# A change to a kernel

A Trainium2 kernel in Tile for eight cores. Each change is traced through the code before it is run; then its result is given, and at the end why.

## The reference

~~~python
import numpy as np
import jax
import jax.numpy as jnp
def _softmax(x, axis=-1):
    return jax.nn.softmax(x, axis=axis)
def _gelu(x):
    return jax.nn.gelu(x, approximate=True)
def _silu(x):
    return jax.nn.silu(x)
def _sigmoid(x):
    return jax.nn.sigmoid(x)
def _layernorm(x, axis=-1, eps=1e-05):
    m = jnp.mean(x, axis=axis, keepdims=True)
    v = jnp.var(x, axis=axis, keepdims=True)
    return (x - m) / jnp.sqrt(v + eps)
def _scatter_add(tgt, idx, src, axis=0):
    return tgt.at[idx].add(src)
def _segment_sum(src, seg, n):
    return jax.ops.segment_sum(src, seg, n)
kernel_name = 'mk_macaron_d1_jaxref_r8_9f22a4'
def setup_float32(seed: int=0):
    np.random.seed(seed)
    _w = jnp.asarray
    def _L0_attn_setup():
        import jax, jax.numpy as jnp
        import numpy as np
        N_HEAD = 32
        ROPE_BASE = 10000.0
        def _rope_cos_sin(T, n_elem, dtype):
            theta = 1.0 / ROPE_BASE ** (jnp.arange(0, n_elem, 2, dtype=dtype) / n_elem)
            seq_idx = jnp.arange(T, dtype=dtype)
            idx_theta = jnp.outer(seq_idx, theta)
            idx_theta2 = jnp.concatenate([idx_theta, idx_theta], axis=-1)
            return (jnp.cos(idx_theta2), jnp.sin(idx_theta2))
        def _apply_rope(x, cos, sin):
            d2 = x.shape[-1] // 2
            rot = jnp.concatenate([-x[..., d2:], x[..., :d2]], axis=-1)
            return x * cos + rot * sin
        key = jax.random.key(0)
        k1, k2, k3, k4 = jax.random.split(key, 4)
        B, T, C = (1, 256, 512)
        s_in = 1.0 / np.sqrt(C)
        return {'x': jax.random.normal(k1, (B, T, C), jnp.float32), 'w_attn': jax.random.normal(k2, (3 * C, C), jnp.float32) * s_in, 'w_proj': jax.random.normal(k3, (C, C), jnp.float32) * s_in, 'adapter_wte': jax.random.normal(k4, (10, C), jnp.float32), 'gating': jnp.ones((1,), jnp.float32)}
    _L0_attn_in = _L0_attn_setup()
    def _L0_ffn_setup():
        import jax, jax.numpy as jnp
        import numpy as np
        HIDDEN = 512
        INTER = 1376
        def _ternary_quantize(w):
            scale = jnp.mean(jnp.abs(w))
            return jnp.clip(jnp.round(w / scale), -1.0, 1.0) * scale
        key = jax.random.key(0)
        kx, kg, ku, kd = jax.random.split(key, 4)
        x = jax.random.normal(kx, (2, 256, HIDDEN), dtype=jnp.float32)
        w_gate = _ternary_quantize(jax.random.normal(kg, (INTER, HIDDEN), dtype=jnp.float32) * 0.02)
        w_up = _ternary_quantize(jax.random.normal(ku, (INTER, HIDDEN), dtype=jnp.float32) * 0.02)
        w_down = _ternary_quantize(jax.random.normal(kd, (HIDDEN, INTER), dtype=jnp.float32) * 0.02)
        return {'x': x, 'w_gate': w_gate, 'w_up': w_up, 'w_down': w_down}
    _L0_ffn_in = _L0_ffn_setup()
    _d = {'L0_attn_x': _L0_attn_in['x'], 'L0_attn_w_attn': _L0_attn_in['w_attn'], 'L0_attn_w_proj': _L0_attn_in['w_proj'], 'L0_attn_adapter_wte': _L0_attn_in['adapter_wte'], 'L0_attn_gating': _L0_attn_in['gating'], 'L0_ffn_w_gate': _L0_ffn_in['w_gate'], 'L0_ffn_w_up': _L0_ffn_in['w_up'], 'L0_ffn_w_down': _L0_ffn_in['w_down']}
    _x0 = _d['L0_attn_x']
    _d['L0_attn_x'] = jax.random.normal(jax.random.fold_in(jax.random.key(0), 1), (4, 512, 512), dtype=_x0.dtype)
    del _x0
    return _d
def reference_float32(L0_attn_x, L0_attn_w_attn, L0_attn_w_proj, L0_attn_adapter_wte, L0_attn_gating, L0_ffn_w_gate, L0_ffn_w_up, L0_ffn_w_down):
    def _L0_attn_ref(x, w_attn, w_proj, adapter_wte, gating):
        import jax, jax.numpy as jnp
        import numpy as np
        N_HEAD = 32
        ROPE_BASE = 10000.0
        def _rope_cos_sin(T, n_elem, dtype):
            theta = 1.0 / ROPE_BASE ** (jnp.arange(0, n_elem, 2, dtype=dtype) / n_elem)
            seq_idx = jnp.arange(T, dtype=dtype)
            idx_theta = jnp.outer(seq_idx, theta)
            idx_theta2 = jnp.concatenate([idx_theta, idx_theta], axis=-1)
            return (jnp.cos(idx_theta2), jnp.sin(idx_theta2))
        def _apply_rope(x, cos, sin):
            d2 = x.shape[-1] // 2
            rot = jnp.concatenate([-x[..., d2:], x[..., :d2]], axis=-1)
            return x * cos + rot * sin
        B, T, C = x.shape
        H = N_HEAD
        hd = C // H
        qkv = jnp.einsum('btc,oc->bto', x, w_attn)
        q, k, v = jnp.split(qkv, 3, axis=-1)
        q = q.reshape(B, T, H, hd).transpose(0, 2, 1, 3)
        k = k.reshape(B, T, H, hd).transpose(0, 2, 1, 3)
        v = v.reshape(B, T, H, hd).transpose(0, 2, 1, 3)
        cos, sin = _rope_cos_sin(T, hd, x.dtype)
        q = _apply_rope(q, cos, sin)
        k = _apply_rope(k, cos, sin)
        scores = jnp.einsum('bhqd,bhkd->bhqk', q, k) / jnp.sqrt(jnp.asarray(hd, x.dtype))
        causal = jnp.tril(jnp.ones((T, T), bool))
        scores = jnp.where(causal, scores, jnp.asarray(-jnp.inf, x.dtype))
        attn = jax.nn.softmax(scores, axis=-1)
        y = jnp.einsum('bhqk,bhkd->bhqd', attn, v)
        aT = adapter_wte.shape[0]
        prefix = adapter_wte[None]
        aqkv = jnp.einsum('btc,oc->bto', prefix, w_attn)
        _, ak, av = jnp.split(aqkv, 3, axis=-1)
        ak = ak.reshape(1, aT, H, hd).transpose(0, 2, 1, 3)
        av = av.reshape(1, aT, H, hd).transpose(0, 2, 1, 3)
        ascores = jnp.einsum('bhqd,xhkd->bhqk', q, ak) / jnp.sqrt(jnp.asarray(C, x.dtype))
        ascores = gating[0] * jax.nn.softmax(ascores.astype(jnp.float32), axis=-1).astype(q.dtype)
        y = y + jnp.einsum('bhqk,xhkd->bhqd', ascores, av)
        y = y.transpose(0, 2, 1, 3).reshape(B, T, C)
        return jnp.einsum('btc,oc->bto', y, w_proj)
    def _L0_ffn_ref(x, w_gate, w_up, w_down):
        import jax, jax.numpy as jnp
        import numpy as np
        HIDDEN = 512
        INTER = 1376
        def _ternary_quantize(w):
            scale = jnp.mean(jnp.abs(w))
            return jnp.clip(jnp.round(w / scale), -1.0, 1.0) * scale
        xf = x.astype(jnp.float32) / 128.0
        gate = jnp.einsum('bsh,ih->bsi', xf, w_gate)
        up = jnp.einsum('bsh,ih->bsi', xf, w_up)
        inter = jax.nn.silu(gate) * up
        inter_q = jnp.trunc(jnp.clip(inter * 128.0, -128.0, 127.0)).astype(jnp.int8)
        down = jnp.einsum('bsi,hi->bsh', inter_q.astype(jnp.float32), w_down)
        out = jnp.trunc(jnp.clip(down * 128.0, -128.0, 127.0)).astype(jnp.int8)
        return out
    x = L0_attn_x
    x = x + 0.5 * _L0_ffn_ref(_layernorm(x, axis=-1), L0_ffn_w_gate, L0_ffn_w_up, L0_ffn_w_down)
    x = x + _L0_attn_ref(_layernorm(x, axis=-1), L0_attn_w_attn, L0_attn_w_proj, L0_attn_adapter_wte, L0_attn_gating)
    x = x + 0.5 * _L0_ffn_ref(_layernorm(x, axis=-1), L0_ffn_w_gate, L0_ffn_w_up, L0_ffn_w_down)
    return x
_drawn_inputs = setup_float32
def setup_float32(seed=0):
    import zlib
    import numpy as np
    out = dict(_drawn_inputs(seed))
    spreads = {}
    factors = {}
    for name, (base, spread) in spreads.items():
        noise = np.random.default_rng([zlib.crc32(name.encode()), seed]).standard_normal(out[name].shape)
        drawn = base * np.exp(spread * noise) if base else spread * noise
        out[name] = jnp.asarray(drawn.astype(out[name].dtype))
    for name, factor in factors.items():
        out[name] = (out[name] * factor).astype(out[name].dtype)
    return out
def setup_inputs():
    return {k: jnp.asarray(v).astype(jnp.bfloat16) for k, v in setup_float32(0).items()}
def reference(**inputs):
    out = reference_float32(**{k: v.astype(jnp.float32) for k, v in inputs.items()})
    return jax.tree.map(lambda v: v.astype(jnp.bfloat16), out)
~~~

## The kernel

This version passes the check below.

~~~python
import numpy as np
import ml_dtypes
import concourse.bass as bass
import concourse.tile as tile
from concourse import mybir
from concourse.libnrt import (
    PhysicalAddress,
    get_dma_mask_from_physical,
    logical_to_physical_core_id,
)
BF = mybir.dt.bfloat16
F32 = mybir.dt.float32
I8 = mybir.dt.int8
ALU = mybir.AluOpType
AF = mybir.ActivationFunctionType
AX = mybir.AxisListType
LIMIT = 16.0 * 64.0**2
HF = 0.5 - 2.0**-17
I_TILES = [i * 128 for i in range(8)] + [992, 1120, 1248]
def input_shard_spec():
    return {"L0_attn_x": (("core_a", "core_b"), None, None)}
def _consts():
    ident = np.eye(128)
    r = np.arange(128)
    rot = r[:, None] == (r[None, :] ^ 8)
    mav = (r[:, None] // 16) == (r[None, :] // 16)
    tri = r[None, :] >= r[:, None]
    sel = np.zeros((128, 128))
    for a in range(10):
        sel[a, a::16] = 1
    par = np.stack([(r // 16) % 2 == 0, (r // 16) % 2 == 1], 1)
    ones = np.zeros((128, 2, 32))
    ones[:, 0, 0:16] = 1
    ones[:, 1, 16:32] = 1
    theta = 1.0 / 10000.0 ** (np.arange(0, 16, 2, dtype=np.float32) / np.float32(16))
    ang = np.outer(np.arange(512, dtype=np.float32), theta.astype(np.float32)).astype(np.float32)
    ang = np.concatenate([ang, ang], -1)
    cos, sin = np.cos(ang).T, np.sin(ang).T
    sgn = np.where(np.arange(16) < 8, -1.0, 1.0)[:, None]
    low = np.where(r[None, :] <= r[:, None], 3e38, -3e38)
    blk = r[:, None] // 16 == np.arange(32)[None, :]
    parts = [
        ident, rot, np.tile(cos, (8, 1)), np.tile(sin * sgn, (8, 1)), mav, tri, sel, par, ones.reshape(128, 64), low, blk
    ]
    names = ["ident", "rot", "cos", "sin", "mav", "tri", "sel", "par", "ones", "low", "blk"]
    offs, o = {}, 0
    for n, p in zip(names, parts):
        offs[n] = (o, o + p.shape[1])
        o += p.shape[1]
    return np.concatenate([p.astype(np.float32) for p in parts], 1).astype(ml_dtypes.bfloat16), offs
def kernel(tc, ins, outs):
    nc = tc.nc
    x, w_attn, w_proj = ins["L0_attn_x"], ins["L0_attn_w_attn"], ins["L0_attn_w_proj"]
    adapter, gating = ins["L0_attn_adapter_wte"], ins["L0_attn_gating"]
    w_gate, w_up, w_down = ins["L0_ffn_w_gate"], ins["L0_ffn_w_up"], ins["L0_ffn_w_down"]
    out = outs[0]
    cdata, coff = _consts()
    cdram = nc.inline_tensor(cdata, name="cdata")
    from contextlib import ExitStack
    with ExitStack() as es:
        P = es.enter_context(tc.sbuf_pool(name="persist", bufs=1))
        W = es.enter_context(tc.sbuf_pool(name="work", bufs=2))
        PR = es.enter_context(tc.sbuf_pool(name="probs", bufs=8))
        ordered = {
            mybir.EngineType.PE,
            mybir.EngineType.Activation,
            mybir.EngineType.DVE,
            mybir.EngineType.Pool,
            mybir.EngineType.SP,
        }
        pT = es.enter_context(tc.psum_pool(name="pT", bufs=2))
        pS = es.enter_context(tc.psum_pool(name="pS", bufs=2))
        pC = es.enter_context(tc.psum_pool(name="pC", bufs=2))
        def T(shape, dt=BF, name=None):
            return P.tile(shape, dt, name=name)
        xn_in = [T([128, 2, 4, 128], name=f"xn_in{p}") for p in range(2)]
        y_in = [T([128, 2, 2, 128], name=f"y_in{p}") for p in range(2)]
        every = [T([128, 8, 512], name=f"every{p}") for p in range(2)]
        part1 = ExitStack()
        part1.enter_context(tc.manual_schedule(engines=ordered))
        consts = T([128, cdata.shape[1]], name="consts")
        cid = coff["rot"][0]
        def C(n, rows=128):
            a, b = coff[n]
            return consts[0:rows, a:b]
        ident = C("ident")
        wrm = T([128, 512], name="wrm")
        nc.vector.memset(wrm[:], 0.0)
        neghalf = T([128, 1], F32, name="neghalf")
        nc.vector.memset(neghalf[:], -0.5)
        euler = T([128, 1], F32, name="euler")
        nc.vector.memset(euler[:], 2.718281828459045)
        onesf = T([128, 128], name="onesf")
        nc.vector.memset(onesf[:], 1.0)
        nhf = T([128, 1], F32, name="nhf")
        nc.vector.memset(nhf[:], -HF)
        dummy = T([1, 1], F32, name="dummy")
        ha = nc.scalar.partition_id() % 2
        xt = T([128, 2, 512], name="xt")
        for p in range(2):
            nc.scalar.dma_start(out=xt[:, p, :], in_=x[0, bass.ds(ha * 128 + p * 256, 128), :])
        nc.scalar.dma_start(out=consts[:, 0:cid], in_=cdram[:, 0:cid])
        nc.scalar.activation(out=dummy[:], in_=neghalf[0:1, :], func=AF.Silu)
        wgT = T([128, 4, 1376], name="wgT")
        wuT = T([128, 4, 1376], name="wuT")
        wdT = T([128, 11, 512], name="wdT")
        def load_gu(i0, i1):
            for w, t in ((w_gate, wgT), (w_up, wuT)):
                nc.sync.dma_start_transpose(out=t[:, :, i0:i1], in_=w[i0:i1, :])
        def load_d(a, n):
            i0 = I_TILES[a]
            nc.sync.dma_start_transpose(out=wdT[:, a : a + n, :], in_=w_down[:, i0 : i0 + n * 128])
        load_gu(0, 256)
        load_gu(256, 512)
        load_gu(512, 1024)
        load_d(0, 4)
        load_gu(1024, 1376)
        load_d(4, 4)
        load_d(8, 3)
        hs = nc.sync.partition_id() % 2
        waT = T([128, 3, 4, 256], name="waT")
        wvT = waT[:, 2]
        for w in (1, 0, 2):
            nc.sync.dma_start_transpose(out=waT[:, w], in_=w_attn[bass.ds(hs * 256 + w * 512, 256), :])
        nc.sync.dma_start(out=consts[:, cid:], in_=cdram[:, cid:])
        ad = T([10, 512], name="ad")
        nc.sync.dma_start(out=ad[:], in_=adapter[:, :])
        gt = T([128, 1], name="gt")
        nc.sync.dma_start(out=gt[:], in_=gating.rearrange("(a b) -> a b", a=1).broadcast_to([128, 1]))
        wp = T([128, 4, 512], name="wp")
        nc.sync.dma_start(out=wp[:], in_=w_proj.rearrange("(b p) c -> p b c", p=128))
        def layernorm_T(src, dst, src2=None, evac=nc.vector.tensor_copy):
            st = W.tile([128, 6], F32, name="st")
            mv = W.tile([128, 2], F32, name="mv")
            rs = W.tile([128, 1], F32, name="rs")
            xn = W.tile([128, 512], BF, name="xn")
            nc.vector.bn_stats(out=st[:], in_=src)
            nc.vector.bn_aggr(out=mv[:], in_=st[:])
            nc.vector.tensor_scalar(rs[:], mv[:, 1:2], 1e-5, None, op0=ALU.add)
            nc.gpsimd.tensor_tensor(out=rs[:], in0=rs[:], in1=neghalf[:], op=ALU.pow)
            yield
            nc.vector.tensor_scalar(xn[:], src if src2 is None else src2, mv[:, 0:1], rs[:], op0=ALU.subtract, op1=ALU.mult)
            ps = pT.tile([128, 4, 128], BF, name="ptx", tag="pT")
            for k in range(4):
                nc.tensor.transpose(ps[:, k, :], xn[:, k * 128 : k * 128 + 128], ident)
            yield
            evac(out=dst, in_=ps[:])
        def run(*gens):
            gens = list(gens)
            while gens:
                for g in list(gens):
                    if next(g, StopIteration) is StopIteration:
                        gens.remove(g)
        def ffn_mm(its, xnT, nt, pool, cols=None):
            ps = pool.tile([128, len(its), 2, nt], F32, name="gu", tag="pS" if pool is pS else "pT")
            for c in cols or (slice(0, nt),):
                for a, it in enumerate(its):
                    i0 = I_TILES[it]
                    for w, wt in enumerate((wgT, wuT)):
                        for k in range(4):
                            nc.tensor.matmul(
                                ps[:, a, w, c],
                                lhsT=wt[:, k, i0 : i0 + 128],
                                rhs=xnT(k, c),
                                start=k == 0,
                                stop=k == 3,
                            )
            return ps
        def ffn_act(ps, its, nt):
            q = len(its)
            shp = [128, q, nt]
            nm = f"{q * nt}"
            s = W.tile(shp, F32, name="silu", tag="silu" + nm)
            v = W.tile(shp, F32, name="vv", tag="vv" + nm)
            c = W.tile(shp, F32, name="clip", tag="clip" + nm)
            w8 = W.tile(shp, I8, name="w8", tag="w8" + nm)
            g, u = ps[:, :, 0, :], ps[:, :, 1, :]
            nc.scalar.activation(out=s[:], in_=g, func=AF.Silu, scale=1.0 / 128)
            nc.vector.tensor_tensor(out=v[:], in0=s[:], in1=u, op=ALU.mult)
            nc.vector.tensor_scalar(c[:], v[:], -HF, 0.0, op0=ALU.add, op1=ALU.max)
            nc.vector.scalar_tensor_tensor(out=w8[:], in0=v[:], scalar=HF, in1=c[:], op0=ALU.add, op1=ALU.min)
            return w8
        def ffn_body(groups, mm, nt, iq, down):
            w8s = []
            for i in range(len(groups) + 2):
                if i < len(groups):
                    w8s.append(ffn_act(mm(i), groups[i], nt))
                if 1 <= i <= len(groups):
                    its = groups[i - 1]
                    nc.scalar.mul(out=iq[:, its[0] : its[0] + len(its), :], in_=w8s[i - 1][:], mul=128.0)
                if i >= 2:
                    down(groups[i - 2])
                yield
        def ffn_out(ps, resid, dst, half=None, n=512):
            c = W.tile([128, n], F32, name="clip2", tag=f"clip2{n}")
            w8 = W.tile([128, n], I8, name="w82", tag=f"w82{n}")
            nc.scalar.activation(out=c[:], in_=ps, func=AF.Relu, bias=nhf[:], scale=1.0)
            nc.vector.scalar_tensor_tensor(out=w8[:], in0=ps, scalar=HF, in1=c[:], op0=ALU.add, op1=ALU.min)
            yield
            nc.vector.scalar_tensor_tensor(out=dst, in0=w8[:], scalar=0.5, in1=resid, op0=ALU.mult, op1=ALU.add)
            if half is not None:
                yield
                nc.scalar.mul(out=half, in_=w8[:], mul=0.5)
        IT_PAIRS = [[0, 1], [2, 3], [4, 5], [6, 7], [8, 9], [10]]
        warm = pS.tile([128, 512], F32, name="warm", tag="pS")
        for i in range(12):
            nc.tensor.matmul(warm[:], lhsT=wrm[:, 0:128], rhs=wrm[:], start=True, stop=True)
        xnT1 = T([128, 4, 2, 128], name="xnT1")
        run(*[layernorm_T(xt[:, p, :], xnT1[:, :, p, :]) for p in range(2)])
        nc.gpsimd.memset(every[0][:].bitcast(F32), 0.0)
        nc.gpsimd.memset(every[1][:].bitcast(F32), 0.0)
        vz = T([128, 4, 8, 96], name="vz")
        nc.gpsimd.memset(vz[:].bitcast(F32), 0.0)
        pa = [T([128, 32, 16], name=f"pa{p}") for p in range(2)]
        for p in range(2):
            nc.gpsimd.memset(pa[p][:].bitcast(F32), 0.0)
        nc.gpsimd.memset(wdT[0:32, 8, :], 0.0)
        iq1 = [T([128, 11, 128], name=f"iq1{t}") for t in range(2)]
        x1 = T([128, 2, 512], F32, name="x1")
        acc = [pC.tile([128, 512], F32, name=f"down{t}", tag="pC") for t in range(2)]
        w8s, pools = {}, [0]
        def M(t, i):
            pools[0] += 1
            pool = pS if pools[0] % 2 else pT
            w8s[t, i] = ffn_mm(IT_PAIRS[i], lambda k, c: xnT1[:, k, t, c], 128, pool)
        def A(t, i):
            w8s[t, i] = ffn_act(w8s[t, i], IT_PAIRS[i], 128)
        def U(t, i):
            M(t, i)
            A(t, i)
        def V(t, i):
            its = IT_PAIRS[i]
            nc.scalar.mul(out=iq1[t][:, its[0] : its[0] + len(its), :], in_=w8s.pop((t, i))[:], mul=128.0)
        def D(t, *pairs):
            for i in pairs:
                for it in IT_PAIRS[i]:
                    nc.tensor.matmul(
                        acc[t][:], lhsT=iq1[t][:, it, :], rhs=wdT[:, it, :], start=it == 0, stop=it == 10
                    )
        U(0, 0), U(0, 1), V(0, 0), U(1, 0), V(0, 1), U(1, 1), V(1, 0), U(0, 2), V(1, 1), U(0, 3), V(0, 2)
        D(0, 0, 1), U(1, 2), V(0, 3), U(0, 4), V(1, 2), U(0, 5), V(0, 4), U(1, 3), V(0, 5)
        D(0, 2, 3), U(1, 4), V(1, 3), D(0, 4, 5)
        def me(arm):
            lg = arm.logical
            base = lg - lg % 8
            phys = lambda r: logical_to_physical_core_id(base + r, arm.node_id_4, trn_type="TRN2")
            return lg % 8, phys
        def masks(ps, pds):
            taken, res = 0, []
            per = 16 // len(pds)
            for pd in pds:
                free = get_dma_mask_from_physical(ps, pd) & ~taken
                mine = [e for e in range(16) if free >> e & 1][:per]
                assert len(mine) == per, (ps, pd, free)
                m = sum(1 << e for e in mine)
                taken |= m
                res.append(m)
            return res
        def transfer(src, dst, pd, mask, sem):
            pa = PhysicalAddress.from_phys(pd)
            return bass.RemoteDMATransfer(
                dma_engine_mask=mask,
                srcs=[src],
                dsts=[bass.Dst(dst, rid=pa.rid, pnc=pa.pnc, write_sem=sem)],
            )
        def pair_send(parts, sem, acquire):
            for arm in tc.SwitchCoreId([mybir.EngineType.Pool], n=128):
                rank, phys = me(arm)
                h = rank % 2
                ps = phys(rank)
                members = [rank - h, rank - h + 1]
                ms = masks(ps, [phys(m) for m in members])
                trs = []
                for dh, (m, mask) in enumerate(zip(members, ms)):
                    src, dst = parts(h, dh)
                    trs.append(transfer(src, dst, phys(m), mask, sem.sem))
                cc.remote_dma_fused(trs)
            cc.wait_inc(sem, 16, acquire=[acquire])
        xnT2 = [T([128, 4, 128], name=f"xnT2{p}") for p in range(2)]
        wpT = T([128, 4, 512], name="wpT")
        def wp_T():
            for k2 in range(2):
                ps = pT.tile([128, 2, 4, 128], BF, name="ptw", tag="pT")
                for k in range(2):
                    for b in range(4):
                        kk = 2 * k2 + k
                        nc.tensor.transpose(ps[:, k, b, :], wp[:, b, kk * 128 : kk * 128 + 128], ident)
                nc.scalar.copy(out=wpT[:, 2 * k2 : 2 * k2 + 2, :], in_=ps[:].rearrange("p k b o -> p k (b o)"))
                yield
        def send_xn(p):
            pair_send(lambda h, dh: (xnT2[p][:], xn_in[p][:, h]), cc.sems[p], xn_in[p][:])
        half1 = T([128, 2, 512], name="half1")
        out0, out1 = (ffn_out(acc[p][:], xt[:, p, :], x1[:, p, :], half1[:, p, :] if p else None) for p in range(2))
        ln0 = layernorm_T(x1[:, 0, :], xnT2[0][:])
        ln1 = layernorm_T(x1[:, 1, :], xnT2[1][:], None, nc.scalar.copy)
        adT = T([128, 4, 10], name="adT")
        akb = T([128, 2, 8, 16], name="akb")
        av = T([10, 256], name="av")
        avb = T([128, 2, 128], name="avb")
        def adapter_kv():
            ps = pT.tile([128, 4, 16], BF, name="ptad", tag="pT")
            for kc in range(4):
                nc.tensor.transpose(ps[:, kc, 0:10], ad[:, kc * 128 : kc * 128 + 128], ident[0:10, 0:10])
            nc.vector.tensor_copy(out=adT[:], in_=ps[:, :, 0:10])
            yield
            psk = pT.tile([128, 2, 10], F32, name="psk", tag="pT")
            for c in range(2):
                for kc in range(4):
                    nc.tensor.matmul(
                        psk[:, c, :],
                        lhsT=waT[:, 1, kc, c * 128 : c * 128 + 128],
                        rhs=adT[:, kc, :],
                        start=kc == 0,
                        stop=kc == 3,
                    )
            nc.vector.memset(akb[:], 0.0)
            for c in range(2):
                nc.vector.tensor_tensor(
                    out=akb[:, c, :, 0:10],
                    in0=psk[:, c, :].unsqueeze(1).broadcast_to([128, 8, 10]),
                    in1=C("mav").rearrange("p (h a) -> p h a", h=8)[:, :, 0:10],
                    op=ALU.mult,
                )
            yield
            psv = pT.tile([128, 256], F32, name="psv", tag="pT")
            for kc in range(4):
                nc.tensor.matmul(psv[0:10], lhsT=adT[:, kc, :], rhs=wvT[:, kc], start=kc == 0, stop=kc == 3)
            nc.vector.tensor_scalar(av[:], psv[0:10], gt[0:10], None, op0=ALU.mult)
            yield
            psv2 = pT.tile([128, 2, 128], F32, name="psv2", tag="pT")
            nc.tensor.matmul(psv2[:], lhsT=C("sel", 10), rhs=av[:], start=True, stop=True)
            nc.vector.tensor_tensor(
                out=avb[:], in0=psv2[:], in1=C("mav").unsqueeze(1).broadcast_to([128, 2, 128]), op=ALU.mult
            )
            yield
        q8 = T([128, 2, 512], name="q8")
        kz = T([128, 2, 2, 512], name="kz")
        parf = T([128, 2], F32, name="parf")
        sqs = T([128, 2, 2, 512], name="sqs")
        ones = C("ones").rearrange("p (a b) -> p a b", a=2)
        tri = C("tri")
        yT = [T([128, 2, 2, 128], name=f"yT{p}") for p in range(2)]
        paT = [T([128, 2, 256], name=f"paT{p}") for p in range(2)]
        def vproj(p):
            xi = xn_in[p]
            for b in range(2):
                ps = pT.tile([128, 8, 2, 16], F32, name="psv_", tag="pT")
                for kc in range(4):
                    nc.tensor.matmul(ps[:], lhsT=xi[:, b, kc, :], rhs=wvT[:, kc], start=kc == 0, stop=kc == 3)
                dst = vz[:, 2 * p + b].rearrange("p a (e y) -> p a e y", e=2)
                nc.scalar.copy(out=dst[:, :, :, 0:16], in_=ps[:])
                yield
        def qk(p, w):
            xi = xn_in[p]
            tok = slice(p * 256, p * 256 + 256)
            ps = pT.tile([128, 2, 256], F32, name="psqk", tag="pT")
            for c in range(2):
                for kc in range(4):
                    nc.tensor.matmul(
                        ps[:, c, :],
                        lhsT=waT[:, w, kc, c * 128 : c * 128 + 128],
                        rhs=xi[:, :, kc, :],
                        start=kc == 0,
                        stop=kc == 3,
                    )
            raw = W.tile([128, 2, 256], BF, name="raw")
            nc.scalar.copy(out=raw[:], in_=ps[:])
            if p:
                nc.gpsimd.tensor_tensor(out=sqs[:, 1 - w, :, tok], in0=raw[:], in1=raw[:], op=ALU.mult)
            else:
                nc.scalar.activation(out=sqs[:, 1 - w, :, tok], in_=raw[:], func=AF.Square)
            yield
            ps2 = pT.tile([128, 2, 256], F32, name="psrot", tag="pT")
            nc.tensor.matmul(ps2[:], lhsT=C("rot"), rhs=raw[:], start=True, stop=True)
            t1 = W.tile([128, 2, 256], BF, name="t1")
            t2 = W.tile([128, 2, 256], BF, name="t2")
            cos, sin = (C(n)[:, tok].unsqueeze(1).broadcast_to([128, 2, 256]) for n in ("cos", "sin"))
            (nc.vector if w or p else nc.gpsimd).tensor_tensor(out=t1[:], in0=raw[:], in1=cos, op=ALU.mult)
            yield
            nc.vector.tensor_tensor(out=t2[:], in0=ps2[:], in1=sin, op=ALU.mult)
            if w == 0:
                nc.vector.tensor_tensor(out=q8[:, :, tok], in0=t1[:], in1=t2[:], op=ALU.add)
            else:
                nc.vector.tensor_tensor(out=t1[:], in0=t1[:], in1=t2[:], op=ALU.add)
                nc.vector.tensor_scalar(kz[:, :, 0, tok], t1[:], C("par")[:, 0:1], None, op0=ALU.mult)
                if p:
                    nc.vector.tensor_scalar(kz[:, :, 1, tok], t1[:], C("par")[:, 1:2], None, op0=ALU.mult)
                else:
                    nc.scalar.activation(out=kz[:, :, 1, tok], in_=t1[:], func=AF.Copy, scale=parf[:, 1:2])
            yield
        def adapter_attn(p):
            ps = pT.tile([128, 2, 16, 16], F32, name="psas", tag="pT")
            for b in range(2):
                for c in range(2):
                    nc.tensor.matmul(
                        ps[:, b, 8 * c : 8 * c + 8, :],
                        lhsT=q8[:, c, (2 * p + b) * 128 : (2 * p + b + 1) * 128],
                        rhs=akb[:, c],
                        start=True,
                        stop=True,
                    )
            s = ps[:].rearrange("p b h a -> p (b h) a")[:, :, 0:10]
            mx = W.tile([128, 32], F32, name="amx")
            e = W.tile([128, 32, 10], F32, name="aexp")
            nc.vector.tensor_reduce(out=mx[:], in_=s, axis=AX.X, op=ALU.max)
            nc.vector.tensor_tensor(
                out=e[:], in0=s, in1=mx[:].unsqueeze(2).broadcast_to([128, 32, 10]), op=ALU.subtract
            )
            yield
            nc.scalar.activation(out=e[:], in_=e[:], func=AF.Exp, scale=512.0**-0.5)
            sm = W.tile([128, 32], F32, name="asum")
            yield
            nc.vector.tensor_reduce(out=sm[:], in_=e[:], axis=AX.X, op=ALU.add)
            nc.vector.reciprocal(out=sm[:], in_=sm[:])
            nc.vector.tensor_tensor(
                out=pa[p][:, :, 0:10], in0=e[:], in1=sm[:].unsqueeze(2).broadcast_to([128, 32, 10]), op=ALU.mult
            )
            yield
            pst = pT.tile([128, 2, 2, 128], BF, name="ptpa", tag="pT")
            for b in range(2):
                for c in range(2):
                    nc.tensor.transpose(
                        pst[:, c, b, :],
                        pa[p][:, b * 16 + c * 8 : b * 16 + c * 8 + 8, :].rearrange("p h a -> p (h a)"),
                        ident,
                    )
            nc.vector.tensor_copy(out=paT[p][:], in_=pst[:].rearrange("p c b q -> p c (b q)"))
            yield
        ssm = T([64, 2, 2], F32, name="ssm")
        flag = T([1, 1], mybir.dt.int32, name="flag")
        esc = T([128, 2], F32, name="esc")
        guard = {}
        ssq = {}
        def bounds_mm(p):
            ps = pT.tile([64, 2, 256], F32, name="ssq", tag="pT")
            for w in range(2):
                for c in range(2):
                    nc.tensor.matmul(
                        ps[32 * c : 32 * c + 32, w, :],
                        lhsT=C("blk"),
                        rhs=sqs[:, w, c, p * 256 : p * 256 + 256],
                        start=True,
                        stop=True,
                        tile_position=(0, 32 * c),
                    )
            ssq[p] = ps
        def bounds_max(p):
            nc.vector.tensor_reduce(out=ssm[:, p, :], in_=ssq[p][:], axis=AX.X, op=ALU.max)
        def decide(p):
            b2 = W.tile([64, 2], F32, name="b2")
            ok = W.tile([64, 1], BF, name="ok")
            if p:
                nc.vector.tensor_tensor(out=b2[:], in0=ssm[:, 0, :], in1=ssm[:, 1, :], op=ALU.max)
            bb = b2 if p else ssm[:, 0, :]
            nc.vector.tensor_scalar(ok[:], bb[:, 0:1], bb[:, 1:2], LIMIT, op0=ALU.mult, op1=ALU.is_le)
            ps = pT.tile([128, 1], F32, name="cnt", tag="pT")
            nc.tensor.matmul(ps[:], lhsT=onesf[0:64, :], rhs=ok[:], start=True, stop=True)
            nc.vector.tensor_scalar(esc[:, p : p + 1], ps[:], 63.5, 0.25, op0=ALU.is_gt, op1=ALU.mult)
            if p:
                nc.vector.tensor_scalar(flag[:], ps[0:1], 63.5, None, op0=ALU.is_lt)
        def load_flag():
            guard["rv"] = nc.values_load(
                flag[:],
                engines=(mybir.EngineType.Pool, mybir.EngineType.PE, mybir.EngineType.DVE),
                min_val=0,
                max_val=1,
                skip_runtime_bounds_check_because="a comparison",
            )
        def exact(p):
            with tc.If(guard["rv"] > 0):
                accs = pC.tile([128, 4, 128], F32, name="accx", tag="pC")
                for b in range(2):
                    for c in range(2):
                        nk = (2 * p + b + 1) * 128
                        q0 = (2 * p + b) * 128
                        acc = accs[:, 2 * b + c, :]
                        for hd in range(8):
                            m, hi = hd // 2, hd % 2
                            rows = slice(32 * m, 32 * m + 32)
                            ps = pS.tile([128, 512], F32, name="sx", tag="pS")
                            nc.tensor.matmul(
                                ps[:, 0:nk],
                                lhsT=q8[rows, c, q0 : q0 + 128],
                                rhs=kz[rows, c, hi, 0:nk],
                                start=True,
                                stop=True,
                                tile_position=(32 * m, 0),
                            )
                            nc.vector.tensor_tensor(
                                out=ps[:, nk - 128 : nk], in0=ps[:, nk - 128 : nk], in1=C("low"), op=ALU.min
                            )
                            mx = W.tile([128, 1], F32, name="mxx")
                            z = W.tile([128, 1], F32, name="zx")
                            ex = W.tile([128, 512], F32, name="ex", tag="clip2512")
                            pr = W.tile([128, 512], BF, name="prx", tag="xn")
                            nc.vector.tensor_reduce(out=mx[:], in_=ps[:, 0:nk], axis=AX.X, op=ALU.max)
                            nc.vector.tensor_scalar(
                                ex[:, 0:nk], ps[:, 0:nk], mx[:], 0.25, op0=ALU.subtract, op1=ALU.mult
                            )
                            nc.gpsimd.tensor_tensor(
                                out=ex[:, 0:nk], in0=euler[:].broadcast_to([128, nk]), in1=ex[:, 0:nk], op=ALU.pow
                            )
                            nc.vector.tensor_reduce(out=z[:], in_=ex[:, 0:nk], axis=AX.X, op=ALU.add)
                            nc.vector.reciprocal(out=z[:], in_=z[:])
                            nc.vector.tensor_scalar(pr[:, 0:nk], ex[:, 0:nk], z[:], None, op0=ALU.mult)
                            pt = pT.tile([128, 4, 128], BF, name="ptxx", tag="pT")
                            for kb in range(nk // 128):
                                nc.tensor.transpose(pt[:, kb, :], pr[:, kb * 128 : kb * 128 + 128], ident)
                            prT = W.tile([128, 4, 128], BF, name="prT", tag="raw")
                            nc.vector.tensor_copy(out=prT[:, 0 : nk // 128], in_=pt[:, 0 : nk // 128])
                            for kb in range(nk // 128):
                                nc.tensor.matmul(
                                    acc[32 * m : 32 * m + 32, :],
                                    lhsT=vz[:, kb, 4 * c + m, 32 * hi : 32 * hi + 32],
                                    rhs=prT[:, kb, :],
                                    start=hi == 0 and kb == 0,
                                    stop=hi == 1 and kb == nk // 128 - 1,
                                    tile_position=(0, 32 * m),
                                    skip_group_check=True,
                                )
                        ax = W.tile([128, 128], F32, name="ax")
                        nc.vector.tensor_copy(out=ax[:], in_=acc)
                        ya = pT.tile([128, 128], F32, name="yax", tag="pT")
                        nc.tensor.matmul(
                            ya[:], lhsT=avb[:, c, :], rhs=paT[p][:, c, b * 128 : b * 128 + 128], start=True, stop=True
                        )
                        nc.vector.tensor_tensor(out=yT[p][:, b, c, :], in0=ax[:], in1=ya[:], op=ALU.add)
        def scores(p, c, u, un):
            e = u // 2
            tot = un[-1][3] + un[-1][2]
            ps = pS.tile([128, 2, 512], F32, name="sc", tag="pS")
            if p:
                nc.tensor.matmul(ps[:, 0, 0:256], lhsT=wrm[:, 0:128], rhs=wrm[:, 0:256], start=True, stop=True)
            for kb, qs, n, off in un:
                for hi in range(2):
                    m = 2 * (u % 2) + hi
                    rows = slice(32 * m, 32 * m + 32)
                    nc.tensor.matmul(
                        ps[:, hi, off : off + n],
                        lhsT=kz[rows, c, e, kb * 128 : kb * 128 + 128],
                        rhs=q8[rows, c, 256 * p + qs : 256 * p + qs + n],
                        start=True,
                        stop=True,
                        tile_position=(32 * m, 0),
                    )
            pr = PR.tile([128, 2, 512], BF, name="pr")
            nc.scalar.activation(out=pr[:, :, 0:tot], in_=ps[:, :, 0:tot], func=AF.Exp, scale=esc[:, p : p + 1])
            return pr
        def mask(p, un, pr):
            if un[0][0] == 2 * p:
                d = pr[:].rearrange("p h (b x) -> p h b x", x=256)[:, :, :, 0:128]
                nc.vector.tensor_tensor(
                    out=d, in0=d, in1=tri.unsqueeze(1).unsqueeze(1).broadcast_to([128, 2, 2, 128]), op=ALU.mult
                )
        def pv(p, c, un, e, prs, nz):
            nkb = 2 * p + 2
            for kb, qs, n, off in un:
                for z in range(2):
                    first = kb == 0 and e == 0 and z == 0
                    for m in range(4):
                        nc.tensor.matmul(
                            nz[32 * m : 32 * m + 32, z, qs : qs + n],
                            lhsT=ones[:, e, :] if z else vz[:, kb, 4 * c + m, 32 * e : 32 * e + 32],
                            rhs=prs[m // 2][:, m % 2, off : off + n],
                            start=first,
                            stop=kb == nkb - 1 and e == 1,
                            tile_position=(0, 32 * m),
                            skip_group_check=True,
                        )
        rzs = {}
        def norm(p, c):
            nz = nzs[p, c]
            rz = W.tile([128, 256], F32, name="rz")
            nc.scalar.activation(out=rz[:], in_=nz[:, 1, :], func=AF.Ln)
            last = nc.scalar.activation(out=rz[:], in_=rz[:], func=AF.Exp, scale=-1.0)
            nc.vector.tensor_tensor(out=rz[:], in0=nz[:, 0, :], in1=rz[:], op=ALU.mult)
            rzs[p, c] = rz
            return last
        def addy(p, c):
            ya = pT.tile([128, 256], F32, name="ya", tag="pT")
            nc.tensor.matmul(ya[:], lhsT=avb[:, c, :], rhs=paT[p][:, c, :], start=True, stop=True)
            nc.vector.tensor_tensor(
                out=yT[p][:, :, c, :],
                in0=rzs[p, c][:].rearrange("p (b q) -> p b q", b=2),
                in1=ya[:].rearrange("p (b q) -> p b q", b=2),
                op=ALU.add,
            )
        SHAPES = [
            [[(0, 0, 256, 0), (1, 128, 128, 256)]],
            [[(0, 0, 256, 0), (1, 0, 256, 256)], [(2, 0, 256, 0), (3, 128, 128, 256)]],
        ]
        batches = [(p, c, un, e) for p in range(2) for c in range(2) for un in SHAPES[p] for e in range(2)]
        nzs = {}
        def attention(plan):
            def flush(late):
                (p, c, un, e), prs = late
                if (p, c) not in nzs:
                    nzs[p, c] = pC.tile([128, 2, 256], F32, name="nz", tag="pC")
                pv(p, c, un, e, prs, nzs[p, c])
            late, open_ = None, None
            for b, (p, c, un, e) in enumerate(batches):
                prs = []
                for m in range(2):
                    prs.append(scores(p, c, 2 * e + m, un))
                    for f in plan.pop(2 * b + m, ()):
                        f()
                    if open_:
                        mask(*open_)
                    open_ = p, un, prs[-1]
                if late:
                    flush(late)
                late = (p, c, un, e), prs
            mask(*open_)
            flush(late)
            assert not plan, plan
        def send_y(p):
            pair_send(lambda h, dh: (yT[p][:, dh], y_in[p][:, h]), cc.sems[2 + p], y_in[p][:])
        x2 = T([128, 2, 512], F32, name="x2")
        fin = T([128, 2, 512], name="fin")
        xnT3 = [T([128, 4, 128], name=f"xnT3{p}") for p in range(2)]
        def proj(p, pj, start):
            for kc in range(4):
                nc.tensor.matmul(
                    pj[:],
                    lhsT=y_in[p][:, kc // 2, kc % 2, :],
                    rhs=wpT[:, kc, :],
                    start=start and kc == 0,
                    stop=kc == 3,
                )
        def proj_ln0():
            pj = pT.tile([128, 512], F32, name="pj", tag="pT")
            proj(0, pj, True)
            nc.vector.tensor_tensor(out=x2[:, 0, :], in0=pj[:], in1=x1[:, 0, :], op=ALU.add)
            yield from layernorm_T(x2[:, 0, :], xnT3[0][:])
        def proj_ln1():
            pj = pC.tile([128, 512], F32, name="pj", tag="pC")
            nc.tensor.matmul(pj[:], lhsT=ident, rhs=xt[:, 1, :], start=True, stop=False)
            nc.tensor.matmul(pj[:], lhsT=ident, rhs=half1[:, 1, :], start=False, stop=False)
            yield
            proj(1, pj, False)
            nc.scalar.copy(out=x2[:, 1, :], in_=pj[:])
            yield from layernorm_T(pj[:], xnT3[1][:], x2[:, 1, :])
        def ffn2(p):
            iq2 = W.tile([128, 11, 128], BF, name="iq2")
            ac = pC.tile([128, 512], F32, name="dn2", tag="pC")
            def down(its):
                for it in its:
                    nc.tensor.matmul(ac[:], lhsT=iq2[:, it, :], rhs=wdT[:, it, :], start=it == 0, stop=it == 10)
            yield from ffn_body(
                IT_PAIRS,
                lambda i: ffn_mm(IT_PAIRS[i], lambda k, c: xnT3[p][:, k, c], 128, pT if i % 2 else pS),
                128,
                iq2,
                down,
            )
            yield from ffn_out(ac[:], x2[:, p, :], fin[:, p, :])
        def gather(p):
            for arm in tc.SwitchCoreId([mybir.EngineType.Pool], n=128):
                rank, phys = me(arm)
                if rank != 0:
                    ps, pd = phys(rank), phys(0)
                    cc.remote_dma_fused(
                        [transfer(fin[:, p, :], every[p][:, rank], pd, get_dma_mask_from_physical(ps, pd), cc.sems[4 + p].sem)]
                    )
                else:
                    n_eng = sum(bin(get_dma_mask_from_physical(phys(r), phys(0))).count("1") for r in range(1, 8))
                    cc.wait_inc(cc.sems[4 + p], n_eng, acquire=[every[p][:]])
            nc.sync.dma_start(out=out[0, 256 * p : 256 * p + 128, :], in_=fin[:, p, :])
            for r in range(1, 8):
                t0 = 256 * p + (r % 2) * 128
                nc.sync.dma_start(out=out[r // 2, t0 : t0 + 128, :], in_=every[p][:, r, :])
        def chain(*gs):
            for g in gs:
                yield from g
        akv, a0, a1 = adapter_kv(), adapter_attn(0), adapter_attn(1)
        q0, q1, k0, k1, v0, v1 = qk(0, 0), qk(1, 0), qk(0, 1), qk(1, 1), vproj(0), vproj(1)
        l0, l1 = proj_ln0(), proj_ln1()
        def st(*gs):
            return [lambda g=g: next(g, None) for g in gs]
        def dense(n):
            ps = pS.tile([128, 512], F32, name="warm", tag="pS")
            for _ in range(n):
                nc.tensor.matmul(ps[:], lhsT=wrm[:, 0:128], rhs=wrm[:], start=True, stop=True)
        wpt = wp_T()
        next(out0)
        M(1, 5)
        D(1, 0, 1)
        V(1, 4)
        run(out0)
        next(ln0)
        cc = es.enter_context(
            tc.collective(
                replica_groups=[list(range(8))],
                shared_outs=[t[:] for t in (*xn_in, *y_in, *every)],
                sems=6,
            )
        )
        A(1, 5)
        D(1, 2, 3)
        V(1, 5)
        nc.scalar.preload_act_table_set("natural_log_exp_and_others")
        dense(3)
        next(ln0)
        run(ln0)
        send_xn(0)
        D(1, 4, 5)
        next(out1)
        next(out1)
        next(ln1)
        run(wpt)
        dense(2)
        nc.vector.tensor_copy(out=parf[:], in_=C("par"))
        next(k0)
        next(q0)
        next(k0)
        next(ln1)
        run(ln1)
        send_xn(1)
        dense(1)
        next(k0)
        next(q0)
        dense(1)
        bounds_mm(0)
        next(q0)
        bounds_max(0)
        for f in st(v0, v0, k1):
            f()
        decide(0)
        run(out1)
        N = lambda p, c: (lambda: norm(p, c))
        Y = lambda p, c: (lambda: addy(p, c))
        plan = {
            0: st(q1),
            1: st(k1, akv),
            2: st(k1, q1, akv),
            3: st(q1),
            4: st(v1) + [lambda: bounds_mm(1)],
            5: st(v1) + [lambda: bounds_max(1)],
            6: st(akv) + [lambda: decide(1)],
            7: [N(0, 0), load_flag] + st(akv),
            8: st(a0),
            9: st(a0),
            10: st(a0),
            11: [N(0, 1)],
            12: st(a0),
            13: [Y(0, 0), Y(0, 1)],
            14: st(a1),
            15: [lambda: exact(0), lambda: send_y(0)] + st(a1),
            16: st(a1),
            18: st(a1),
            19: [N(1, 0)],
            20: [Y(1, 0)] + st(l0),
            21: st(l0),
            22: st(l0),
        }
        attention(plan)
        part1.close()
        last_exp = norm(1, 1)
        addy(1, 1)
        for g in (akv, a0, a1, q0, q1, k0, k1, v0, v1, l0, wpt):
            assert next(g, None) is None
        es.enter_context(tc.issue_after(last_exp.ins))
        nc.scalar.preload_act_table(AF.Silu)
        f0, f1 = ffn2(0), ffn2(1)
        next(f0)
        exact(1)
        send_y(1)
        next(l1)
        next(f0)
        next(f0)
        next(l1)
        next(f0)
        next(l1)
        next(f0)
        next(f0)
        run(l1)
        run(f0)
        gather(0)
        run(f1)
        gather(1)
~~~

## The check

Each version is built for the chip and then run in the instruction-level simulator with its race detector on. The run must end, and the outputs must be finite and agree with the reference within bounds. A version can fail by a data race, a semaphore race, a deadlock, NaN or inf, wrong values, a read of memory that it has not written, or a refusal by the build. The simulator fills memory that was never written with NaN and refuses most reads of bytes that still belong to an earlier tile. Tile gives a tile its slot at its first write; tiles of one tag take their slots in the order in which the code first writes them, while other ready work may be reordered; a deadlock over slots is found when the kernel is built.

## Change 1, to the kernel above

~~~diff
--- before.py
+++ after.py
@@ -24,7 +24,7 @@
     r = np.arange(128)
     rot = r[:, None] == (r[None, :] ^ 8)
     mav = (r[:, None] // 16) == (r[None, :] // 16)
-    tri = r[None, :] >= r[:, None]
+    tri = np.where(r[None, :] >= r[:, None], 0.0, -30000.0)
     sel = np.zeros((128, 128))
     for a in range(10):
         sel[a, a::16] = 1
@@ -529,8 +529,9 @@
             e = u // 2
             tot = un[-1][3] + un[-1][2]
             ps = pS.tile([128, 2, 512], F32, name="sc", tag="pS")
-            if p:
-                nc.tensor.matmul(ps[:, 0, 0:256], lhsT=wrm[:, 0:128], rhs=wrm[:, 0:256], start=True, stop=True)
+            diagonal = un[0][0] == 2 * p
+            if not diagonal:
+                nc.tensor.matmul(ps[:, 0, 0:384], lhsT=wrm[:, 0:128], rhs=wrm[:, 0:384], start=True, stop=True)
             for kb, qs, n, off in un:
                 for hi in range(2):
                     m = 2 * (u % 2) + hi
@@ -543,15 +544,20 @@
                         stop=True,
                         tile_position=(32 * m, 0),
                     )
+            if diagonal:
+                for hi in range(2):
+                    for kb, qs, n, off in un:
+                        nc.tensor.matmul(
+                            ps[:, hi, off : off + 128],
+                            lhsT=ident,
+                            rhs=tri,
+                            start=False,
+                            stop=True,
+                            skip_group_check=True,
+                        )
             pr = PR.tile([128, 2, 512], BF, name="pr")
             nc.scalar.activation(out=pr[:, :, 0:tot], in_=ps[:, :, 0:tot], func=AF.Exp, scale=esc[:, p : p + 1])
             return pr
-        def mask(p, un, pr):
-            if un[0][0] == 2 * p:
-                d = pr[:].rearrange("p h (b x) -> p h b x", x=256)[:, :, :, 0:128]
-                nc.vector.tensor_tensor(
-                    out=d, in0=d, in1=tri.unsqueeze(1).unsqueeze(1).broadcast_to([128, 2, 2, 128]), op=ALU.mult
-                )
         def pv(p, c, un, e, prs, nz):
             nkb = 2 * p + 2
             for kb, qs, n, off in un:
@@ -597,20 +603,16 @@
                 if (p, c) not in nzs:
                     nzs[p, c] = pC.tile([128, 2, 256], F32, name="nz", tag="pC")
                 pv(p, c, un, e, prs, nzs[p, c])
-            late, open_ = None, None
+            late = None
             for b, (p, c, un, e) in enumerate(batches):
                 prs = []
                 for m in range(2):
                     prs.append(scores(p, c, 2 * e + m, un))
                     for f in plan.pop(2 * b + m, ()):
                         f()
-                    if open_:
-                        mask(*open_)
-                    open_ = p, un, prs[-1]
                 if late:
                     flush(late)
                 late = (p, c, un, e), prs
-            mask(*open_)
             flush(late)
             assert not plan, plan
         def send_y(p):
@@ -723,23 +725,22 @@
         bounds_mm(0)
         next(q0)
         bounds_max(0)
-        for f in st(v0, v0, k1):
+        decide(0)
+        for f in st(v0, v0):
             f()
-        decide(0)
-        run(out1)
         N = lambda p, c: (lambda: norm(p, c))
         Y = lambda p, c: (lambda: addy(p, c))
         plan = {
-            0: st(q1),
-            1: st(k1, akv),
-            2: st(k1, q1, akv),
-            3: st(q1),
-            4: st(v1) + [lambda: bounds_mm(1)],
+            0: st(k1),
+            1: st(q1, akv),
+            2: st(k1, akv),
+            3: st(k1, q1),
+            4: st(q1, v1) + [lambda: bounds_mm(1)],
             5: st(v1) + [lambda: bounds_max(1)],
             6: st(akv) + [lambda: decide(1)],
             7: [N(0, 0), load_flag] + st(akv),
             8: st(a0),
-            9: st(a0),
+            9: st(a0) + [lambda: run(out1)],
             10: st(a0),
             11: [N(0, 1)],
             12: st(a0),
~~~

### Trace

1. The diff, hunk by hunk.
 - `_consts`: `tri` changes from 1/0 to 0.0/-30000.0, still 128 bf16 columns, so the offsets stay.
 - `scores`, head: the warming matmul is issued for `not diagonal` instead of `p`, and is 384 columns wide in bank 0 of `ps`.
 - `scores`, tail: on diagonal units, full-array matmuls of `ident` by `tri` go onto `ps[:, hi, off : off + 128]` with `start=False`. `mask` is removed.
 - `attention`: `open_` and the `mask` calls go.
 - Prelude: `decide(0)` moves up, and one `k1` step and `run(out1)` leave.
 - `plan`: `k1` is now at 0, 2, 3, `q1` at 1, 3, 4, and `run(out1)` at 9.

2. Is the mask oriented properly? `scores` has `lhsT=kz[... kb*128 ...]`, so partitions are keys and columns are queries. `ident.T @ tri` is `tri`, which is 0 where column >= row, meaning query >= key, and about -29952 elsewhere in bf16. With `esc` 0.25, exp of about -7488 is 0. If the guard clears `esc`, exp gives 1 everywhere, which is finite, and `exact` replaces the result. The constants are right. `tri` lies in `consts[:, cid:]`, loaded by the sync DMA before use. Both operands are bf16 in SBUF, the output is fp32 in PSUM and 128 columns wide, so the instruction is legal.

3. Do the offsets name the diagonal blocks? For p=0, `un` is `(0, 0, 256, 0), (1, 128, 128, 256)`. The diagonal block of kb 0 is columns 0..127 (queries 0..127), and that of kb 1 is columns 256..383. For p=1 the second unit `(2, 0, 256, 0), (3, 128, 128, 256)` has the same form. The first p=1 unit has `un[0][0]` = 0, not 2, so it is not diagonal. The offsets are right.

4. Banks of `ps`: the shape is [128, 2, 512] fp32, which is 4 KiB per partition, so `hi`=0 is one bank and `hi`=1 the next. The total is pT 2 + pS 2*2 + pC 2 = 8 banks, unchanged. The warming matmul covers 0..383 of bank 0 in a non-diagonal unit. The real matmuls there cover 0..255 and 256..511 with `start=True`, so they overwrite it. This closes.

5. What do the written-bits hold when the mask matmul comes? First diagonal unit, p=0, bank `hi`=0, in PE order:
 - kb 0: `start=True`, columns 0..255. The bits of the whole bank are cleared, then 0..255 are set.
 - kb 1: `start=True`, columns 256..383. The Trainium skill's PSUM page states that a first matmul clears bits over the whole 2 KiB bank in the quadrants it writes, whichever bytes it covers, leaving data in place. M is 128 here, so all four quadrants are cleared. Now only 256..383 are set. Columns 0..255 still hold scores, with clear bits.
 - Mask, kb 0: `start=False` on columns 0..127. The bits are clear, so the output overwrites. The scores are replaced by 0 or -29952.
 - Mask, kb 1: `start=False` on columns 256..383. The bits are set, so it adds. This block is right.
 Bank `hi`=1 goes the same way, because kb 0 and kb 1 both start there too.

6. Could the clear be narrower than the bank, so that the scores survive? `pv` in the unchanged code gives `start=first` only for z=0 at kb 0, e 0, while its z=1 columns 256..511 of the same bank begin with `start=False`. That needs a clear reaching columns the starting matmul does not write. The printed code therefore depends on the same rule, and the suspicion of step 5 stands. `skip_group_check=True` silences the group check and changes nothing in the bits.

7. What comes out? For queries 0..127 against keys 0..127, `pr` becomes exp(0) = 1 on and below the diagonal instead of exp(score/4). Attention for those tokens becomes a plain causal mean. For p=1 it happens at `(2, 0, 256, 0)`: queries 256..383 against keys 256..383 get weight 1 while keys 0..255 keep exp(score/4). Everything is finite: the sum in `nz[:, 1, :]` is at least 1 for each query, because the diagonal gives 1, so `Ln` is safe.

8. Is the error large enough? Layernormed inputs with weights scaled by 1/sqrt(512) give q and k entries near unit size, so score/4 has a spread near 1. The true weights then vary by a factor of e in either direction. Early tokens have few keys, so their attention output is off by an amount comparable with the output itself, against x of unit size. At token 1, weights 1/2, 1/2 replace for instance 0.73, 0.27. Half of all tokens, across all heads, are touched. Averaging shrinks the error for later tokens of the first block; the second block also misweights up to 128 keys against 256. A bf16-sized bound would not cover this.

9. Row tiles in one bank: kb 0 and kb 1 of one `hi` use the same row tile m, and the mask uses all 128 rows, sharing that row group. The page on TensorE says matmuls start and end in program order. The two `hi` banks take different row tiles but are different banks. No collision follows.

10. Readers of `pr`: `mask` formerly sat between `Exp` and `pv`. Now `pv` reads the tile that `scores` wrote, and Tile tracks that dependency. No leftover user of `open_` or `mask` remains.

11. Generator counts: `qk` yields three times, and `k1` gets 0, 2, 3 and `q1` gets 1, 3, 4. `akv` has 1, 2, 6, 7 for four yields. p=1 scores begin at index 8, after `q8` and `kz` are finished at 4. `bounds_mm(1)` at 4 follows both first steps that write `sqs`. `vproj(0)` still precedes the first flush.

12. Slots: `raw`, `t1`, `t2` have two buffers. K takes one and Q the other, and `t1` of K is finished at 3 before Q's step 3 at 4. In pT, K's `psrot` is written at 2 and `psk` at 2, and `psk` is read at 2, before Q's `psrot` needs its slot. `run(out1)` at 9 reads `w8` of tag `w82512`, whose next tile comes only in `ffn2`; `half1` is read in `proj_ln1`, after `attention`. `decide(0)` uses `ssm` written by `bounds_max(0)` just before. No cycle is seen.

13. Weighing: build rules, ordering, slots and finiteness show no fault. The certain fault, on every schedule since PE order is fixed, is that the second `start=True` in each bank clears the bits of columns 0..127, so the additive mask overwrites the first diagonal block's scores. The forecast is finite but wrong attention outputs for tokens 0..127 and 256..383 of each batch row.

Verdict before the run: it gives wrong values (chance of passing: 4 in 100).

### Result

The version gave wrong values.

~~~text
AssertionError: relative error 1.416315e-01 > 2e-2
assert 0.1416314880312745 < 0.02
~~~

## Trying a fix

Step 5 of the trace found it: in each diagonal bank kb 1's `start=True` clears the bits of columns 0..127, so kb 0's mask overwrites its scores. Step 7's causal mean fits the relative error 0.1416 against 0.02. Each mask must be added before the next start.

~~~diff
--- before.py
+++ after.py
@@ -545,7 +545,6 @@
                         tile_position=(32 * m, 0),
                     )
-            if diagonal:
-                for hi in range(2):
-                    for kb, qs, n, off in un:
+                if diagonal:
+                    for hi in range(2):
                         nc.tensor.matmul(
                             ps[:, hi, off : off + 128],
~~~

Each mask now follows its own block's score matmul in the same bank, with the bits of those columns set, so it adds. The next block's start clears bits but leaves the masked data. Matmul count, PSUM space and schedule of the other steps stay. The risk is a smaller numeric fault or an ordering fault in the moved prelude that the wrong values hid; steps 11 and 12 found none. Chance of passing: 92 in 100.

The patched version passed the check.

The pass confirms that the masks now add to the scores. The patch cures the fault and keeps the whole change; the patched version was not run on a chip. "kb 1's `start=True`" holds for p=0; for p=1 it is kb 3's. Another cure would be to give `start=True` only to the score matmuls of `un[0][0]`, with `skip_group_check=True` on the others as on the mask matmuls, so that no later start comes in the bank.

## Why change 1 failed

The deciding rule is on the Trainium skill's PSUM page: a first matmul clears the written-bits of the whole 2 KiB bank in the quadrants it writes and leaves the data. The kernel before the change also had both starts, protected because nothing accumulated afterwards and `mask` multiplied in SBUF. A chip would give wrong values too, by the measured rule on that page; not run.

The trace in hindsight. The forecast was right, and its cause is the real one. Step 5 decided it, and step 6 supported the bank-wide clear from `pv`. One statement in step 7 is false: the sum in `nz[:, 1, :]` is not at least 1 for each query because the diagonal gives 1. For queries 128..255 and 384..511 the mask adds properly, so the diagonal weight is exp(score/4), which may be below 1; the sum is still positive, and the outputs stayed finite. Only the forecast's finiteness leaned on it, and for that a positive sum is enough; the forecast of wrong values does not rest on it. Recounted: 8 banks in step 4, four `akv` yields in step 11, and -29952 × 0.25 = -7488 in step 2 all hold. The result settles step 8's doubt about size, though its weights 0.73 and 0.27 were an illustration. The patched version keeps the reordered plan and passed, which supports steps 11 and 12 within the simulator. No second fault showed.

To carry over. When a change adds an accumulating matmul onto a PSUM bank already filled by several starting matmuls, replay the written-bits in issue order: on trn2 each start clears the bits of the whole bank in its quadrants, so no start in the same bank and quadrants may come between a matmul and what is to be added onto its output.
